# A change to a kernel

A Trainium2 kernel in raw Bass. Each change is traced through the code before it is run; then its result is given, and at the end why.

## The inputs

From the reference program:

~~~python
kernel_name = 'mk_xattn_seq_d2_seqx_r8_ae75f2'
~~~

The reference program's inputs, by name, type and shape:

~~~text
x: float32 [4, 256, 256]
ctx_2048: float32 [4, 256, 256]
mask_1x1xSxS2_fc1: float32 [1, 1, 256, 256]
mask_Bx1xSxS2_ff1: float32 [4, 1, 256, 256]
L0_xattn_ln1_s: float32 [256]
L0_xattn_ln1_b: float32 [256]
L0_xattn_w_qkv: float32 [256, 768]
L0_xattn_b_qkv: float32 [768]
L0_xattn_w_ao: float32 [256, 256]
L0_xattn_b_ao: float32 [256]
L0_xattn_ln2_s: float32 [256]
L0_xattn_ln2_b: float32 [256]
L0_xattn_w_q: float32 [256, 256]
L0_xattn_b_q: float32 [256]
L0_xattn_w_kv: float32 [256, 512]
L0_xattn_b_kv: float32 [512]
L0_xattn_w_co: float32 [256, 256]
L0_xattn_b_co: float32 [256]
L0_xattn_ln3_s: float32 [256]
L0_xattn_ln3_b: float32 [256]
L0_xattn_w1: float32 [256, 1024]
L0_xattn_b1: float32 [1024]
L0_xattn_w2: float32 [1024, 256]
L0_xattn_b2: float32 [256]
L1_xattn_ln1_scale: float32 [256]
L1_xattn_ln1_offset: float32 [256]
L1_xattn_wq1: float32 [256, 2048]
L1_xattn_bq1: float32 [2048]
L1_xattn_wk1: float32 [256, 2048]
L1_xattn_bk1: float32 [2048]
L1_xattn_wv1: float32 [256, 2048]
L1_xattn_bv1: float32 [2048]
L1_xattn_wo1: float32 [2048, 256]
L1_xattn_bo1: float32 [256]
L1_xattn_bias_k1: float32 [1, 1, 16, 128]
L1_xattn_bias_v1: float32 [1, 1, 16, 128]
L1_xattn_ln2_scale: float32 [256]
L1_xattn_ln2_offset: float32 [256]
L1_xattn_wq2: float32 [256, 2048]
L1_xattn_bq2: float32 [2048]
L1_xattn_wk2: float32 [256, 2048]
L1_xattn_bk2: float32 [2048]
L1_xattn_wv2: float32 [256, 2048]
L1_xattn_bv2: float32 [2048]
L1_xattn_wo2: float32 [2048, 256]
L1_xattn_bo2: float32 [256]
L1_xattn_bias_k2: float32 [1, 1, 16, 128]
L1_xattn_bias_v2: float32 [1, 1, 16, 128]
L1_xattn_ln_mlp_scale: float32 [256]
L1_xattn_ln_mlp_offset: float32 [256]
L1_xattn_w_fc1: float32 [256, 1024]
L1_xattn_b_fc1: float32 [1024]
L1_xattn_w_fc2: float32 [1024, 256]
L1_xattn_b_fc2: float32 [256]
~~~

## The kernel

This version passes the check below. Parts that the changes do not touch are left out, as marked.

~~~python
from contextlib import ExitStack
import concourse.bass as bass
import concourse.mybir as mybir
P = 128
B, S, D = 4, 256, 256
TOK = B * S
NT = TOK // P
KD = D // P
QT = S // P
H0, HD0 = 16, 16
H1, HD1 = 16, 128
FF = 1024
# ... lines 13 to 19 left out
HG = P // HD0
TURN_LAG, PV_LAG = 3, 4
# ... lines 22 to 24 left out
for _name, _n in (("ln1_s", 2), ("ln1_b", 2), ("bq_s", 2), ("bk_s", 2), ("bv_s", 2), ("ln2_s", 2), ("ln2_b", 2),
                  ("bq_c", 2), ("bk_c", 2), ("bv_c", 2), ("ln3_s", 2), ("ln3_b", 2), ("b1", 8),
# ... lines 27 to 32 left out
def build(nc, x_in, enc_in, mask_self, mask_cross, consts, vec_in, row_in, w_qkv_in, w_ao_in, w_q_in, w_kv_in,
# ... lines 34 to 39 left out
    with ExitStack() as ctx:
        def sb(name, shape, dt=f32):
            return in_turn.enter_context(nc.sbuf_tensor(name, shape, dt))
        def sem(name):
            return ctx.enter_context(nc.semaphore(name))
        in_turn = ctx
        x_acc = sb("x_acc", [P, NT, D])
        encT = sb("encT", [P, KD, TOK], f32)
        encTh = sb("encTh", [P, KD, TOK], f32r)
        encTl = sb("encTl", [P, KD, TOK], f32r)
        const = sb("const", [P, P + HG])
        ident = const[:, 0:P]
        head_rows = [const[:, P + j:P + j + 1] for j in range(HG)]
        vec = sb("vec", [P, NVEC])
# ... lines 54 to 59 stand in the diff
        rstd = sb("rstd", [P, NT])
        xn = sb("xn", [P, NT, D])
        w_up = sb("w_up", [P, KD, FF])
        w_down = sb("w_down", [P, NF, D])
        hT = sb("hT", [P, KD, TOK])
        raw_qk = [sb(f"raw_qk{i}", [P, 2, KD, HD1]) for i in range(2)]
        raw_v = sb("raw_v", [P, KD, 2 * HD1])
        raw_o = sb("raw_o", [P, 2, D])
        raw_vb = sb("raw_vb", [P, 2, 2 * HD1])
        bkh = sb("bkh", [P, PH * H1], f32r)
# ... lines 70 to 72 left out
        in_turn.close()
        in_turn = ctx
        ch = sb("ch", [P, 2, TOK], f32r)
        cl = sb("cl", [P, 2, TOK], f32r)
        first = ExitStack()
        in_turn = first
        w_qkv = sb("w_qkv", [P, KD, 3 * D])
        w_ao = sb("w_ao", [P, KD, D])
        w_q = sb("w_q", [P, KD, D])
        w_kv = sb("w_kv", [P, KD, 2 * D])
# ... lines 83 to 92 stand in the diff
        umin = sb("umin", [P, 2, QT])
        p0 = [sb(f"p0_{i}", [P, QT, S]) for i in range(2)]
# ... lines 95 to 101 stand in the diff
        hTh = sb("hTh", [P, KD, TOK], f32r)
        hTl = sb("hTl", [P, KD, TOK], f32r)
        wqk_h = [sb(f"wqk_h{i}", [P, 2, KD, HD1], f32r) for i in range(2)]
        wqk_l = [sb(f"wqk_l{i}", [P, 2, KD, HD1], f32r) for i in range(2)]
        wv_h = sb("wv_h", [P, KD, 2 * HD1], f32r)
        wv_l = sb("wv_l", [P, KD, 2 * HD1], f32r)
        wo_h = sb("wo_h", [P, 2, D], f32r)
        wo_l = sb("wo_l", [P, 2, D], f32r)
        v_bias = sb("v_bias", [P, 2 * HD1])
        qh = sb("qh", [P, 2, TOK], f32r)
# ... lines 112 to 125 left out
        bank = [ctx.enter_context(nc.psum_tensor(f"bank{i}", [P, CH], f32)) for i in range(8)]
        d_x, d_enc, d_const, d_vec, d_row = sem("d_x"), sem("d_enc"), sem("d_const"), sem("d_vec"), sem("d_row")
        d_m, d_w0, d_up = sem("d_m"), sem("d_w0"), sem("d_up")
        d_up2 = sem("d_up2")
        d_qk = [sem("d_qk0"), sem("d_qk1")]
        d_v, d_o, d_vb, d_out = sem("d_v"), sem("d_o"), sem("d_vb"), sem("d_out")
        init = sem("init")
        enc_mm, enc_ev = sem("enc_mm"), sem("enc_ev")
        enc_hi, enc_lo = sem("enc_hi"), sem("enc_lo")
        ln_st, ln_mv, ln_eps, ln_rstd, ln_xn = (sem(n) for n in ("ln_st", "ln_mv", "ln_eps", "ln_rstd", "ln_xn"))
        ln_mm, ln_ev = sem("ln_mm"), sem("ln_ev")
        hsp = sem("hsp")
        a_encb, a_mask = sem("a_encb"), sem("a_mask")
# ... lines 139 to 144 stand in the diff
        g_mm, g_hi, g_lo = sem("g_mm"), sem("g_hi"), sem("g_lo")
        v_mm, v_t, v_hi, v_lo = sem("v_mm"), sem("v_t"), sem("v_hi"), sem("v_lo")
        s_mm, s_max, s_nm, s_exp, s_rs, s_pn = (sem(n) for n in ("s_mm", "s_max", "s_nm", "s_exp", "s_rs", "s_pn"))
        t_mm, t_hi, t_lo = sem("t_mm"), sem("t_hi"), sem("t_lo")
        pv_mm, c_hi, c_lo = sem("pv_mm"), sem("c_hi"), sem("c_lo")
        o_mm, o_x = sem("o_mm"), sem("o_x")
        PAST = 4
        def start_counts(eng, *signals):
            for signal in signals:
                eng.sem_inc(signal, PAST)
        def col(name, i=0):
            return vec[:, ds(VEC[name] + i, 1)]
# ... lines 157 to 162 left out
        def before(a, kind, b):
            return (0, B - 1) if isinstance(a, int) and a == B else (kind, b - 1)
# ... lines 165 to 186 left out
        def _(sp):
# ... lines 188 to 190 left out
            for wt, src in ((w_qkv, w_qkv_in), (w_ao, w_ao_in), (w_q, w_q_in), (w_kv, w_kv_in), (w_co, w_co_in)):
                sp.dma_start(wt[:, :, :], src.rearrange("(k p) n -> p k n", p=P)).then_inc(d_w0, 16)
# ... lines 193 to 195 left out
            def load_pair(n, first):
                for i in range(2):
# ... lines 198 to 201 left out
                    if i == 0:
# ... lines 203 to 208 left out
                        sp.dma_start(raw_vb[:, :, :], vb_in[ds(n, 1)].rearrange(
                            "a (c m) -> a c m", c=2).to_broadcast([P, 2, 2 * HD1])).then_inc(d_vb, 16)
# ... lines 211 to 230 left out
                sp.dma_start(out[2 * j * P:(2 * j + 2) * P, :].rearrange("(t p) d -> p t d", p=P),
                             x_acc[:, 2 * j:2 * j + 2, :]).then_inc(d_out, 16)
            sp.wait_ge(d_out, 16 * (NT // 2))
        @block.gpsimd
        def _(pool):
            count_reg = pool.alloc_register()
            other_reg = pool.alloc_register()
            start_counts(pool, v_lo)
            pool.dma_start(const[:, :], consts).then_inc(d_const, 16)
            pool.dma_start(vec[:, :], vec_in).then_inc(d_vec, 16)
# ... lines 241 to 247 stand in the diff
                               ALU.mult, ALU.mult).then_inc(init, 1)
            pool.wait_ge(init, 4)
            pool.tensor_tensor(bkl[:, :], vec[:, VEC["bias_k"]:VEC["bias_k"] + PH * H1], bkh[:, :],
                               ALU.subtract).then_inc(init, 1)
            def layer_norm(call):
                c, t0, n, _ = call
                count = held(pool, count_reg, t0 + n)
                pool.wait_ge(init, 3)
                pool.wait_ge(ln_mv, count)
                pool.tensor_scalar(var_eps[:, 0:n], mean_var[:, 0:n, 1], 1.0, EPS, ALU.mult,
                                   ALU.add).then_inc(ln_eps, 1)
# ... lines 259 to 262 left out
            def key_rows(g, h, unit):
                if h % HG == 0:
                    count = held(pool, count_reg, unit + 1)
                else:
                    count = None
                if isinstance(g, int) and g < 4:
                    used = None
                else:
                    used = held(pool, other_reg, g - 3)
                pool.wait_ge(init, 3)
                if count is not None:
# ... lines 274 to 281 stand in the diff
                pool.wait_ge(init, 3)
                pool.wait_ge(a_rs, count)
                if turned is not None:
                    pool.wait_ge(a_tmm, turned)
                for t in range(QT):
                    pool.tensor_scalar(pn0[h % 4][:, t, :], p0[h % 2][:, t, :], rsum0[:, h % 4, t:t + 1], 1.0,
                                       ALU.mult, ALU.mult).then_inc(a_pn, 1)
            def attention0(a, kind, b, first, next):
                g = a * H0
                if first:
# ... lines 292 to 294 left out
                for s in range(H0):
                    if s + 2 < H0:
                        key_rows(g + s + 2, s + 2, a * 2 + (s + 2) // HG)
                    elif next is not None:
                        key_rows(g + s + 2, s + 2 - H0, a * 2 + 2)
                    if s >= 1:
                        normalise(g + s - 1, s - 1)
                    elif not first:
                        normalise(g - 1, H0 - 1)
                    if s == 5 and next is not None:
                        layer_norm(ln_l0(a + 1, 0))
                        if next[0] == 1:
                            pool.wait_ge(a_vmm, a * 2 + 2)
                            pool.tensor_copy(encb[:, :, :], encT[:, :, ds(next[1] * S, S)]).then_inc(a_encb, 1)
                if next is None:
                    normalise(g + H0 - 1, H0 - 1)
            all_l0(attention0)(pool)
            pool.tensor_scalar(encTh[:, :, :], encT[:, :, :], 1.0, 1.0, ALU.mult, ALU.mult).then_inc(enc_hi, 1)
            pool.wait_ge(enc_hi, 1)
            pool.tensor_tensor(encTl[:, :, :], encT[:, :, :], encTh[:, :, :], ALU.subtract).then_inc(enc_lo, 1)
            layer_norm(LN_MLP0)
            def split_lo(lo, raw, hi, s):
                pool.tensor_tensor(lo, raw, hi, ALU.subtract).then_inc(s, 1)
# ... lines 318 to 330 left out
            def key_bias(n, c, scores_done):
                count = held(pool, count_reg, PAST + scores_done)
                pool.wait_ge(init, 3)
                pool.wait_ge(s_mm, count)
                for dst, src in ((kh, bkh), (kl, bkl)):
                    pool.tensor_copy(dst[:, :, 2 * c:2 * c + 2, S:SP], src[:, ds(n * 2, 2)].unsqueeze(
                        2).unsqueeze(3).to_broadcast([P, 2, 2, 2])).then_inc(kb, 1)
            def norm(g, s):
                count = held(pool, count_reg, g + 1)
                turned = held(pool, other_reg, PAST + g - 1)
                pool.wait_ge(init, 3)
                pool.wait_ge(t_mm, turned)
                pool.wait_ge(s_rs, count)
                for t in range(QT):
                    pool.tensor_scalar(pn[s % 2][:, t, :], pr[s % 4][:, t, 0:S], rs[:, s % 4, t:t + 1], 1.0,
                                       ALU.mult, ALU.mult).then_inc(s_pn, 1)
            def value_lo(n, j):
                pool.wait_ge(v_hi, n * 4 + j + 1)
                pool.tensor_tensor(vl[:, 2 * j:2 * j + 2, :], vt[j % 2][:, :, :], vh[:, 2 * j:2 * j + 2, :],
                                   ALU.subtract).then_inc(v_lo, 1)
# ... lines 351 to 386 left out
                layer_norm(ln_l1(ph))
                value_lo(n0, 0)
                value_lo(n0, 1)
                pair(n0, True, False)
                with pool.Fori(1, PAIRS - 1) as p:
                    pair(n0 + p, False, False)
                pair(n0 + (PAIRS - 1), False, True)
            layer_norm(LN_MLP1)
        @block.scalar
# ... lines 396 to 401 stand in the diff
                for j in range(n // 2):
                    count = held(act, count_reg, t0 // 2 + j + 1)
                    act.wait_ge(d_vec, 16)
                    act.wait_ge(ln_mm, count)
# ... lines 406 to 422 stand in the diff
                act.activation(ct0[:, m, :], bank[4 + m][:, 0:S], ACT.Identity,
                               bias=col(("bv_s", "bv_c")[kind], m), scale=1.0).then_inc(a_cev, 1)
            def attention0(a, kind, b, first, next):
                g = a * H0
                def normed(a, kind):
                    names = (("ln1_s", "ln1_b"), ("ln2_s", "ln2_b"))[kind]
                    ln_out(ln_l0(a, 0), hb, lambda k: col(names[0], k), lambda k: col(names[1], k))
                def pt(g, h):
# ... lines 431 to 450 stand in the diff
                        vals((a * 2 + 1, 1))
                        if not first:
# ... lines 453 to 458 stand in the diff
                        context((a * 2, 0), kind)
                        if next is not None:
                            vals((a * 2 + 2, 0))
                if next is None:
                    for s in range(TURN_LAG):
                        pt(g + H0 + s - TURN_LAG, H0 + s - TURN_LAG)
                    context((a * 2 + 1, 1), kind)
            for j in range(NT // 2):
                act.wait_ge(enc_mm, j + 1)
                for k in range(KD):
                    act.activation(encT[:, k, 2 * j * P:(2 * j + 2) * P], bank[j % 2][:, k * S:(k + 1) * S],
                                   ACT.Copy).then_inc(enc_ev, 1)
            all_l0(attention0)(act)
            def mlp(call, m, func, scale, offset, bias):
                ln_out(call, hT, scale, offset)
                for c in range(TOK // CH):
                    for f in range(NF):
                        act.wait_ge(m_up, (2 * m + c) * NF + f + 1)
                        act.activation(gelu[:, f, :], bank[f % 4][:, :], func, bias=bias(f),
                                       scale=1.0).then_inc(m_gelu, 1)
            mlp(LN_MLP0, 0, ACT.Gelu_apprx_tanh, lambda k: col("ln3_s", k), lambda k: col("ln3_b", k),
                lambda f: col("b1", f))
            def proj_hi(n, i, turn=None):
                grp, head = n * 8 + (i if turn is None else turn), n * 2 + group_head(i)
# ... lines 483 to 486 left out
                if group_is_key(i):
                    act.activation(kh[:, hh, 2 * c:2 * c + 2, 0:S], bank[6][:, :].rearrange(
                        "p (b s) -> p b s", b=2), ACT.Identity, bias=col("bk", head), scale=1.0).then_inc(g_hi, 1)
                else:
                    act.activation(qh[:, hh, c * CH:(c + 1) * CH], bank[6][:, :], ACT.Identity,
                                   bias=col("bq", head), scale=1.0).then_inc(g_hi, 1)
            def split_hi(hi, raw, loaded, count, s):
                act.wait_ge(loaded, count)
                act.activation(hi, raw, ACT.Copy).then_inc(s, 1)
# ... lines 496 to 504 left out
            def value_hi(n, j):
                act.wait_ge(v_t, PAST + n * 4 + j + 1)
                act.activation(vh[:, 2 * j:2 * j + 2, :], vt[j % 2][:, :, :], ACT.Copy).then_inc(v_hi, 1)
            def pt_hi(g, s):
                act.wait_ge(t_mm, PAST + g + 1)
                act.activation(pth[s % 2][:, :, :], bank[4][:, :], ACT.Copy).then_inc(t_hi, 1)
            def ctx_hi(g, s, n):
# ... lines 512 to 515 left out
                act.activation(ch[:, hh, b * S:(b + 1) * S], bank[5][:, 0:S], ACT.Identity,
                               bias=col("bias_v", n * 2 + hh), scale=1.0).then_inc(c_hi, 1)
            def exps(g, s):
                act.wait_ge(s_nm, g + 1)
                for t in range(QT):
                    act.activation(pr[s % 4][:, t, :], bank[2 * (s % 2) + t][:, 0:S + 1], ACT.Exp,
                                   bias=nm[:, s % 4, t:t + 1], scale=float(HD1) ** -0.5,
# ... lines 523 to 555 left out
            with act.Fori(0, PH) as ph:
# ... lines 557 to 565 left out
                ln_out(ln_l1(ph), hT, lambda k: col("lnx_s", ph * 2 + k), lambda k: col("lnx_b", ph * 2 + k))
                act.wait_ge(ln_ev, ln_l1(ph)[1] + NT)
                act.activation(hTh[:, :, :], hT[:, :, :], ACT.Copy).then_inc(hsp, 1)
# ... lines 569 to 582 left out
            mlp(LN_MLP1, 1, ACT.Gelu, lambda k: col("lnm_s", k), lambda k: col("lnm_b", k),
                lambda f: col("b_fc1", f))
        @block.vector
        def _(dve):
# ... lines 587 to 599 left out
            def ln_rows(call):
                c, t0, n, x0 = call
                dve.wait_ge(ln_rstd, c + 1)
                for t in range(n):
                    if t == 0 and not (isinstance(c, int) and c == 0):
                        dve.wait_ge(ln_mm, t0 // 2)
                    dve.tensor_scalar(xn[:, t, :], x_acc[:, ds(x0 + t, 1), :].rearrange("p a d -> p (a d)"),
                                      mean_var[:, t, 0:1], rstd[:, t:t + 1], ALU.subtract,
                                      ALU.mult).then_inc(ln_xn, 1)
            def layer_norm(call):
                ln_stats(call)
# ... lines 611 to 619 stand in the diff
                    used = held(dve, other_reg, a * (2 * H0))
                    dve.wait_ge(d_x, 16)
                    dve.wait_ge(a_u, used)
                    dve.wait_ge(d_m, loaded)
                else:
                    dve.wait_ge(d_m, 16)
                dve.tensor_copy(msk[:, :, :], msk_next[:, :, :]).then_inc(a_mask, 1)
                dve.tensor_scalar(pen[:, :, :], msk_next[:, :, :], -MASKED, MASKED, ALU.mult,
                                  ALU.add).then_inc(a_mask, 1)
                dve.wait_ge(a_mask, i * 2 + 2)
            def add_out0(a, b):
                dve.wait_ge(a_omm, a + 1)
                xs = x_acc[:, ds(b * QT, QT), :]
                dve.tensor_tensor(xs, xs, bank[7][:, :].rearrange("p (t d) -> p t d", t=QT), ALU.add).then_inc(a_x, 1)
            def row_sums(g, h):
                dve.wait_ge(a_p, g * 2 + 2)
                dve.reciprocal(rsum0[:, h % 4, :], psum0[:, h % 4, :]).then_inc(a_rs, 1)
            def attention0(a, kind, b, first, next):
# ... lines 638 to 648 stand in the diff
                    if s >= 1 or not first:
                        row_sums(g - 1, (s - 1) % H0)
                    count = held(dve, count_reg, g + 1)
                    used = None if isinstance(g, int) and g < 2 else held(dve, other_reg, g * 2 - 2)
                    dve.wait_ge(a_mask, 2)
                    if used is not None:
                        dve.wait_ge(a_p, used)
                    dve.wait_ge(a_t, count)
# ... lines 657 to 664 stand in the diff
                            dve.wait_ge(d_x, 16)
                            dve.wait_ge(a_x, count)
                        ln_stats(ln_l0(a + 1, next[1]))
                    if s == 6 and next is not None:
# ... lines 669 to 678 stand in the diff
            dve.wait_ge(d_vec, 16)
            dve.wait_ge(d_const, 16)
            dve.wait_ge(enc_mm, NT // 2)
            all_l0(attention0)(dve)
            def mlp(call, m):
                layer_norm(call)
                for c in range(TOK // CH):
                    for j in range(2):
                        g = 2 * (2 * m + c) + j
                        dve.wait_ge(m_down, g + 1)
                        xs = x_acc[:, 4 * c + 2 * j:4 * c + 2 * j + 2, :]
                        dve.tensor_tensor(xs, xs, bank[4 + j][:, :].rearrange("p (t d) -> p t d", t=2),
                                          ALU.add).then_inc(m_x, 1)
            mlp(LN_MLP0, 0)
            dve.wait_ge(m_x, NT // 2)
            def proj_lo(n, i, turn=None):
                head, hh, c = n * 2 + group_head(i), group_head(i), i // 4
                dve.wait_ge(g_hi, n * 8 + (i if turn is None else turn) + 1)
                if group_is_key(i):
                    dve.scalar_tensor_tensor(out=kl[:, hh, 2 * c:2 * c + 2, 0:S],
                                             in0=bank[6][:, :].rearrange("p (b s) -> p b s", b=2),
                                             scalar=col("bk", head), in1=kh[:, hh, 2 * c:2 * c + 2, 0:S],
                                             op0=ALU.add, op1=ALU.subtract).then_inc(g_lo, 1)
                else:
                    dve.scalar_tensor_tensor(out=ql[:, hh, c * CH:(c + 1) * CH], in0=bank[6][:, :],
                                             scalar=col("bq", head), in1=qh[:, hh, c * CH:(c + 1) * CH],
                                             op0=ALU.add, op1=ALU.subtract).then_inc(g_lo, 1)
            def pt_lo(g, s):
                dve.wait_ge(t_hi, g + 1)
                dve.tensor_tensor(ptl[s % 2][:, :, :].rearrange("p t k -> p (t k)"), bank[4][:, :],
                                  pth[s % 2][:, :, :].rearrange("p t k -> p (t k)"), ALU.subtract).then_inc(t_lo, 1)
            def ctx_lo(g, s, n):
                hh, b = s % 2, s // 2
                dve.wait_ge(c_hi, g + 1)
                dve.scalar_tensor_tensor(out=cl[:, hh, b * S:(b + 1) * S], in0=bank[5][:, 0:S],
                                         scalar=col("bias_v", n * 2 + hh), in1=ch[:, hh, b * S:(b + 1) * S],
                                         op0=ALU.add, op1=ALU.subtract).then_inc(c_lo, 1)
            def row_max(g, s):
# ... lines 717 to 721 left out
                dve.tensor_scalar(nm[:, s % 4, :], mx[:, s % 4, :], -float(HD1) ** -0.5, None,
                                  ALU.mult).then_inc(s_nm, 1)
# ... lines 724 to 726 left out
            def values(n, j):
# ... lines 728 to 730 left out
                dve.tensor_tensor(vt[j % 2][:, :, :], bank[7][:, :].rearrange("p (t m) -> p t m", t=2),
                                  v_bias[:, :].unsqueeze(1).to_broadcast([P, 2, 2 * HD1]), ALU.add).then_inc(v_t, 1)
            def add_out(n, j):
                dve.wait_ge(o_mm, PAST + n * 4 + j + 1)
                xs = x_acc[:, 2 * j:2 * j + 2, :]
                dve.tensor_tensor(xs, xs, bank[7][:, :].rearrange("p (t d) -> p t d", t=2),
                                  ALU.add).then_inc(o_x, 1)
# ... lines 738 to 763 left out
            with dve.Fori(0, PH) as ph:
# ... lines 765 to 772 left out
                dve.tensor_tensor(hTl[:, :, :], hT[:, :, :], hTh[:, :, :], ALU.subtract).then_inc(hsp, 1)
# ... lines 774 to 787 left out
                ctx_lo(g + 7, 7, n)
                for j in range(1, B):
                    add_out(n, j)
                dve.wait_ge(o_x, PAST + (n0 + PAIRS) * 4)
            mlp(LN_MLP1, 1)
        @block.tensor
        def _(pe):
            count_reg = pe.alloc_register()
            other_reg = pe.alloc_register()
# ... lines 797 to 802 stand in the diff
                        last = pe.transpose(bank[bk][:, k * S + t * P:k * S + (t + 1) * P],
                                            src[:, 2 * j + t, k * P:(k + 1) * P], ident)
                last.then_inc(signal, 1)
            for j in range(NT // 2):
                if j >= 2:
                    pe.wait_ge(enc_ev, 2 * (j - 1))
                transposes(xn, j, j % 2, enc_mm)
            def layer_norm(call):
                _, t0, n, _ = call
# ... lines 812 to 816 left out
            def mm_bias(dst, r, first=True):
                pe.matmul(dst, ones[0:1, :], row[0:1, ds(r, 1), :].rearrange("p a d -> p (a d)"),
                          start=first, stop=False)
            def source(kind):
                return ((w_qkv, D, 2 * D, hb), (w_kv, 0, D, encb))[kind]
            def queries(unit, kind):
                u, m = unit
                wq = (w_qkv, w_q)[kind]
                for k in range(KD):
                    last = pe.matmul(bank[7 - m][:, 0:S], wq[:, k, m * P:(m + 1) * P], hb[:, k, :],
                                     start=(k == 0), stop=(k == KD - 1))
                last.then_inc(a_qmm, 1)
            def keys(unit, kind):
                u, m = unit
                w, koff, _, src = source(kind)
                for k in range(KD):
                    last = pe.matmul(bank[6 + m][:, 0:S], w[:, k, koff + m * P:koff + (m + 1) * P], src[:, k, :],
                                     start=(k == 0), stop=(k == KD - 1))
                last.then_inc(a_kmm, 1)
            def vals(unit, kind):
                u, m = unit
                w, _, voff, src = source(kind)
                for t in range(QT):
                    for k in range(KD):
                        last = pe.matmul(bank[7 - m][:, t * P:(t + 1) * P], src[:, k, t * P:(t + 1) * P],
                                         w[:, k, voff + m * P:voff + (m + 1) * P], start=(k == 0), stop=(k == KD - 1))
                last.then_inc(a_vmm, 1)
            def scores0(a, s):
# ... lines 845 to 856 stand in the diff
                if not (isinstance(g, int) and g < 2):
                    pe.wait_ge(a_tev, g - 1)
                for kt in range(QT):
                    for t in range(QT):
                        last = pe.transpose(bank[2 + h % 2][:, kt * S + t * P:kt * S + (t + 1) * P],
                                            pn0[h % 4][:, t, kt * P:(kt + 1) * P], ident)
                last.then_inc(a_tmm, 1)
            def pv0(a, h):
                g, m, j = a * H0 + h, h // HG, h % HG
                if j == 0:
                    pe.wait_ge(a_vev, a * 4 + 2 * m + 2)
                    if not (isinstance(a, int) and a == 0):
                        pe.wait_ge(a_cev, a * 2 + m - 1)
# ... lines 870 to 879 stand in the diff
                    pe.wait_ge(a_cev, a * 2 + 2)
                    if not (isinstance(a, int) and a == 0):
                        pe.wait_ge(a_x, a)
                mm_bias(bank[7][:, t * D:(t + 1) * D], kind)
                for k in range(KD):
                    last = pe.matmul(bank[7][:, t * D:(t + 1) * D], ct0[:, k, t * P:(t + 1) * P],
                                     (w_ao, w_co)[kind][:, k, :], start=False, stop=(k == KD - 1))
                if t == QT - 1:
                    last.then_inc(a_omm, 1)
            def attention0(a, kind, b, first, next):
                if first:
                    layer_norm(ln_l0(0, 0))
                    pe.wait_ge(ln_ev, 2)
                    queries((0, 0), 0)
                    keys((0, 0), 0)
                    pe.wait_ge(a_qev, 1)
                    vals((0, 0), 0)
                for s in range(H0):
                    scores0(a, s)
                    if s >= TURN_LAG:
                        turn0(a * H0 + s - TURN_LAG, s - TURN_LAG)
                    elif not first:
                        turn0(a * H0 + s - TURN_LAG, s - TURN_LAG + H0)
                    if s >= PV_LAG:
                        pv0(a, s - PV_LAG)
                    elif not first:
                        pv0(a - 1, s - PV_LAG + H0)
                    if s == 1:
                        queries((a * 2 + 1, 1), kind)
                    if s == 2:
                        pe.wait_ge(a_vev, a * 4 + 2)
                        keys((a * 2 + 1, 1), kind)
                    if s == 3:
                        pe.wait_ge(a_qev, a * 2 + 2)
                        vals((a * 2 + 1, 1), kind)
                    if s == 5:
                        pe.wait_ge(a_kev, a * 2 + 2)
                    if s in (5, 6) and not first:
                        out0(a - 1, before(a, kind, b)[0], s - 5)
                    if next is not None:
                        if s == 7:
                            pe.wait_ge(a_vev, a * 4 + 4)
                            layer_norm(ln_l0(a + 1, 0))
                        if s == 9:
# ... lines 924 to 926 left out
                            queries((a * 2 + 2, 0), next[0])
                        if s == 10:
                            if next[0] == 1:
                                pe.wait_ge(a_encb, a - (B - 2))
                            keys((a * 2 + 2, 0), next[0])
                        if s == 12:
                            pe.wait_ge(a_qev, a * 2 + 3)
                            vals((a * 2 + 2, 0), next[0])
                if next is None:
                    for s in range(H0, H0 + PV_LAG):
                        if s - TURN_LAG < H0:
                            turn0(a * H0 + s - TURN_LAG, s - TURN_LAG)
                        pv0(a, s - PV_LAG)
                    for t in range(QT):
                        out0(a, kind, t)
# ... lines 942 to 947 stand in the diff
                pe.wait_ge(ln_ev, call[1] + NT)
                for c in range(TOK // CH):
                    for f in range(NF):
                        n = (2 * m + c) * NF + f
                        if c > 0 or f >= 4:
                            pe.wait_ge(m_gelu, n - 3)
                        for k in range(KD):
                            last = pe.matmul(bank[f % 4][:, :], w_up[:, k, f * P:(f + 1) * P],
                                             hT[:, k, c * CH:(c + 1) * CH], start=(k == 0), stop=(k == KD - 1))
                        last.then_inc(m_up, 1)
                    pe.wait_ge(m_gelu, (2 * m + c + 1) * NF)
                    for j in range(2):
                        if c > 0:
                            pe.wait_ge(m_x, 2 * (2 * m + c) + j - 1)
                        for t in range(2):
                            dst = bank[4 + j][:, t * D:(t + 1) * D]
                            mm_bias(dst, bias_row)
                            for f in range(NF):
                                last = pe.matmul(dst, gelu[:, f, (2 * j + t) * P:(2 * j + t + 1) * P], w_down[:, f, :],
                                                 start=False, stop=(f == NF - 1))
# ... lines 968 to 977 stand in the diff
                for k in range(KD):
                    last = mm3(bank[6][:, :], wqk_h[hh][:, w, k, :], wqk_l[hh][:, w, k, :],
                               src_h[:, k, c * CH:(c + 1) * CH], src_l[:, k, c * CH:(c + 1) * CH],
                               k == 0, k == KD - 1)
                last.then_inc(g_mm, 1)
            def scores(g, s):
                hh, b = s % 2, s // 2
                pe.wait_ge(s_exp, PAST + g * 2 - 2)
                for t in range(QT):
                    at = b * S + t * P
                    last = mm3(bank[2 * (s % 2) + t][:, 0:SP], qh[:, hh, at:at + P], ql[:, hh, at:at + P],
                               kh[:, hh, b, :], kl[:, hh, b, :], True, True)
                last.then_inc(s_mm, 1)
            def turn(g, s):
                pe.wait_ge(t_lo, PAST + g)
                pe.wait_ge(s_pn, g * 2 + 2)
                for kt in range(QT):
                    for t in range(QT):
                        last = pe.transpose(bank[4][:, kt * S + t * P:kt * S + (t + 1) * P],
                                            pn[s % 2][:, t, kt * P:(kt + 1) * P], ident)
                last.then_inc(t_mm, 1)
            def pv(g, s, n):
# ... lines 1000 to 1004 left out
                for kt in range(QT):
                    last = mm3(bank[5][:, 0:S], vh[:, 2 * b + kt, hh * P:(hh + 1) * P],
                               vl[:, 2 * b + kt, hh * P:(hh + 1) * P], pth[s % 2][:, kt, :], ptl[s % 2][:, kt, :],
                               kt == 0, kt == QT - 1)
                last.then_inc(pv_mm, 1)
            def values(n, j, free, count):
                pe.wait_ge(free, PAST + count)
                for t in range(2):
                    at = (2 * j + t) * P
                    for k in range(KD):
                        last = mm3(bank[7][:, t * S:(t + 1) * S], encTh[:, k, at:at + P],
                                   encTl[:, k, at:at + P], wv_h[:, k, :], wv_l[:, k, :], k == 0, k == KD - 1)
                last.then_inc(v_mm, 1)
            def attn_out(n, j, free, count, bias_row=None):
# ... lines 1019 to 1023 left out
                for t in range(2):
                    at = (2 * j + t) * P
                    dst = bank[7][:, t * D:(t + 1) * D]
                    if bias_row is not None:
                        mm_bias(dst, bias_row)
                    for hh in range(2):
                        last = mm3(dst, ch[:, hh, at:at + P], cl[:, hh, at:at + P], wo_h[:, hh, :],
                                   wo_l[:, hh, :], bias_row is None and hh == 0, hh == 1)
# ... lines 1032 to 1122 left out
def kernel(**inputs):
# ... lines 1124 to 1133 left out
    packs = {
        "ln1_s": L0["ln1_s"], "ln1_b": L0["ln1_b"], "bq_s": bqkv[:D], "bk_s": bqkv[D:2 * D], "bv_s": bqkv[2 * D:],
        "ln2_s": L0["ln2_s"], "ln2_b": L0["ln2_b"], "bq_c": L0["b_q"], "bk_c": bkv[:D], "bv_c": bkv[D:],
# ... lines 1137 to 1146 left out
    rows_of = _np.arange(P)[:, None] // HD0 == _np.arange(HG)[None]
# ... lines 1148 to 1168 left out
    for name, v in feeds.items():
        v = _np.ascontiguousarray(v)
        arrays[f"in_{name}"] = v
        args.append(nc.dram_tensor(f"in_{name}", v.shape, _mybir.dt.from_np(v.dtype), kind="ExternalInput").ap())
    out = nc.dram_tensor("out_x", (TOK, D), _mybir.dt.float32, kind="ExternalOutput").ap()
# ... lines 1174 to 1176 left out
~~~

## The check

Each version is built for the chip and then run in the instruction-level simulator with its race detector on. The run must end, and the outputs must be finite and agree with the reference within bounds. A version can fail by a data race, a semaphore race, a deadlock, NaN or inf, wrong values, a read of memory that it has not written, or a refusal by the build. The simulator fills memory that was never written with NaN and refuses most reads of bytes that still belong to an earlier tile.

## Change 1, to the kernel above

~~~diff
--- before.py
+++ after.py
@@ -54,6 +54,7 @@
         row = sb("row", [1, len(ROWS), D])
         ones = sb("ones", [1, P])
         neg_half = sb("neg_half", [P, NT])
+        zeros = sb("zeros", [P, 1])
         stats = sb("stats", [P, NT, 6])
         mean_var = sb("mean_var", [P, NT, 2])
         var_eps = sb("var_eps", [P, NT])
@@ -83,10 +84,12 @@
         w_co = sb("w_co", [P, KD, D])
         hb = sb("hb", [P, KD, S])
         encb = sb("encb", [P, KD, S])
-        q0 = sb("q0", [P, KD, S])
-        kx = sb("kx", [P, KD, S])
-        kp = [sb(f"kp{i}", [P, S]) for i in range(4)]
-        v0 = sb("v0", [P, QT, H0, HD0 + P])
+        q0h, q0l = sb("q0h", [P, KD, S], f32r), sb("q0l", [P, KD, S], f32r)
+        kxh, kxl = sb("kxh", [P, KD, S], f32r), sb("kxl", [P, KD, S], f32r)
+        kph = [sb(f"kph{i}", [P, S], f32r) for i in range(4)]
+        kpl = [sb(f"kpl{i}", [P, S], f32r) for i in range(4)]
+        v0h = sb("v0h", [P, QT, H0, HD0 + P], f32r)
+        v0l = sb("v0l", [P, QT, H0, HD0 + P], f32r)
         msk_next, msk, pen = sb("msk_next", [P, QT, S]), sb("msk", [P, QT, S]), sb("pen", [P, QT, S])
         tm = [sb(f"tm{i}", [P, QT, S]) for i in range(2)]
         um = [sb(f"um{i}", [P, QT, S]) for i in range(2)]
@@ -95,7 +98,8 @@
         psum0 = sb("psum0", [P, 4, QT])
         rsum0 = sb("rsum0", [P, 4, QT])
         pn0 = [sb(f"pn0_{i}", [P, QT, S]) for i in range(4)]
-        pt0 = [sb(f"pt0_{i}", [P, QT, S]) for i in range(2)]
+        pt0h = [sb(f"pt0h{i}", [P, QT, S], f32r) for i in range(2)]
+        pt0l = [sb(f"pt0l{i}", [P, QT, S], f32r) for i in range(2)]
         ct0 = sb("ct0", [P, KD, S])
         first.close()
         in_turn = ctx
@@ -139,6 +143,8 @@
         a_qmm, a_qev, a_kmm, a_kev, a_vmm, a_vev = (sem(n) for n in ("a_qmm", "a_qev", "a_kmm", "a_kev", "a_vmm", "a_vev"))
         a_kp, a_s, a_t, a_u, a_p, a_rs, a_pn, a_tmm, a_tev, a_pv, a_cev = (sem(n) for n in (
             "a_kp", "a_s", "a_t", "a_u", "a_p", "a_rs", "a_pn", "a_tmm", "a_tev", "a_pv", "a_cev"))
+        a_qhi, a_khi, a_vhi, a_thi = (sem(n) for n in ("a_qhi", "a_khi", "a_vhi", "a_thi"))
+        a_zero = sem("a_zero")
         a_omm, a_x = sem("a_omm"), sem("a_x")
         m_up, m_gelu, m_down, m_x = (sem(n) for n in ("m_up", "m_gelu", "m_down", "m_x"))
         w_qk, w_v, w_o, w_vb, kb = (sem(n) for n in ("w_qk", "w_v", "w_o", "w_vb", "kb"))
@@ -241,7 +247,7 @@
             pool.dma_start(row[:, :, :], row_in).then_inc(d_row, 16)
             pool.memset(ones[:, :], 1.0).then_inc(init, 1)
             pool.memset(neg_half[:, :], -0.5).then_inc(init, 1)
-            pool.memset(v0[:, :, :, HD0:HD0 + P], 0.0).then_inc(init, 1)
+            pool.memset(zeros[:, :], 0.0).then_inc(init, 1)
             pool.wait_ge(init, 3)
             pool.wait_ge(d_vec, 16)
             pool.tensor_scalar(bkh[:, :], vec[:, VEC["bias_k"]:VEC["bias_k"] + PH * H1], 1.0, 1.0,
@@ -274,8 +280,9 @@
                     pool.wait_ge(a_kev, count)
                 if used is not None:
                     pool.wait_ge(a_s, used)
-                pool.tensor_scalar(kp[h % 4][:, :], kx[:, h // HG, :], head_rows[h % HG], 1.0, ALU.mult,
-                                   ALU.mult).then_inc(a_kp, 1)
+                for dst, src in ((kph, kxh), (kpl, kxl)):
+                    pool.tensor_scalar(dst[h % 4][:, :], src[:, h // HG, :], head_rows[h % HG],
+                                       -float(HD0) ** -0.5, ALU.mult, ALU.mult).then_inc(a_kp, 1)
             def normalise(g, h):
                 count = held(pool, count_reg, g + 1)
                 turned = None if isinstance(g, int) and g < 4 else held(pool, other_reg, g - 3)
@@ -396,6 +403,10 @@
         def _(act):
             count_reg = act.alloc_register()
             start_counts(act, s_exp)
+            act.wait_ge(init, 3)
+            for t in (v0h, v0l):
+                act.activation(t[:, :, :, HD0:HD0 + P], zeros[:, 0:1].unsqueeze(2).unsqueeze(3).to_broadcast(
+                    [P, QT, H0, P]), ACT.Copy).then_inc(a_zero, 1)
             act.wait_ge(d_vec, 16)
             def ln_out(call, dst, scale, offset):
                 _, t0, n, _ = call
@@ -406,17 +417,22 @@
                     for k in range(KD):
                         act.activation(dst[:, k, 2 * j * P:(2 * j + 2) * P], bank[6 + j % 2][:, k * S:(k + 1) * S],
                                        ACT.Identity, bias=offset(k), scale=scale(k)).then_inc(ln_ev, 1)
+            def queries(unit, kind):
+                u, m = unit
+                act.wait_ge(a_qmm, u + 1)
+                act.activation(q0h[:, m, :], bank[7 - m][:, 0:S], ACT.Identity,
+                               bias=col(("bq_s", "bq_c")[kind], m), scale=1.0).then_inc(a_qhi, 1)
             def keys(unit, kind):
                 u, m = unit
                 act.wait_ge(a_kmm, u + 1)
-                act.activation(kx[:, m, :], bank[6 + m][:, 0:S], ACT.Identity,
-                               bias=col(("bk_s", "bk_c")[kind], m), scale=1.0).then_inc(a_kev, 1)
+                act.activation(kxh[:, m, :], bank[6 + m][:, 0:S], ACT.Identity,
+                               bias=col(("bk_s", "bk_c")[kind], m), scale=1.0).then_inc(a_khi, 1)
             def vals(unit):
                 u, m = unit
                 act.wait_ge(a_vmm, u + 1)
                 for t in range(QT):
-                    act.activation(v0[:, t, m * HG:(m + 1) * HG, 0:HD0], bank[7 - m][:, t * P:(t + 1) * P].rearrange(
-                        "p (h d) -> p h d", h=HG), ACT.Copy).then_inc(a_vev, 1)
+                    act.activation(v0h[:, t, m * HG:(m + 1) * HG, 0:HD0], bank[7 - m][:, t * P:(t + 1) * P].rearrange(
+                        "p (h d) -> p h d", h=HG), ACT.Copy).then_inc(a_vhi, 1)
             def context(unit, kind):
                 u, m = unit
                 act.wait_ge(a_pv, u * HG + HG)
@@ -431,20 +447,23 @@
                     act.wait_ge(a_tmm, g + 1)
                     if not (isinstance(g, int) and g < 2):
                         act.wait_ge(a_pv, g - 1)
-                    act.activation(pt0[h % 2][:, :, :], bank[2 + h % 2][:, :], ACT.Copy).then_inc(a_tev, 1)
+                    act.activation(pt0h[h % 2][:, :, :], bank[2 + h % 2][:, :], ACT.Copy).then_inc(a_thi, 1)
                 if first:
                     normed(0, 0)
+                    queries((0, 0), 0)
                     keys((0, 0), 0)
                     vals((0, 0))
                 for s in range(H0):
+                    if s >= TURN_LAG or not first:
+                        pt(g + s - TURN_LAG, (s - TURN_LAG) % H0)
                     act.wait_ge(a_u, (g + s) * 2 + 2)
                     if not (isinstance(g, int) and g + s < 2):
                         act.wait_ge(a_pn, (g + s) * 2 - 2)
                     for t in range(QT):
                         act.activation(p0[s % 2][:, t, :], um[s % 2][:, t, :], ACT.Exp, bias=umin[:, s % 2, t:t + 1],
                                        scale=-1.0, accum_out=psum0[:, s % 4, t:t + 1]).then_inc(a_p, 1)
-                    if s >= TURN_LAG or not first:
-                        pt(g + s - TURN_LAG, (s - TURN_LAG) % H0)
+                    if s == 1:
+                        queries((a * 2 + 1, 1), kind)
                     if s == 2:
                         keys((a * 2 + 1, 1), kind)
                     if s == 4:
@@ -453,6 +472,8 @@
                             context((a * 2 - 1, 1), before(a, kind, b)[0])
                     if s == 7 and next is not None:
                         normed(a + 1, next[0])
+                    if s == 9 and next is not None:
+                        queries((a * 2 + 2, 0), next[0])
                     if s == 10 and next is not None:
                         keys((a * 2 + 2, 0), next[0])
                     if s == 12:
@@ -611,9 +632,25 @@
                 ln_rows(call)
             def queries(unit, kind):
                 u, m = unit
-                dve.wait_ge(a_qmm, u + 1)
-                dve.tensor_scalar(q0[:, m, :], bank[7 - m][:, 0:S], col(("bq_s", "bq_c")[kind], m),
-                                  -float(HD0) ** -0.5, ALU.add, ALU.mult).then_inc(a_qev, 1)
+                dve.wait_ge(a_qhi, u + 1)
+                dve.scalar_tensor_tensor(out=q0l[:, m, :], in0=bank[7 - m][:, 0:S], scalar=col(("bq_s", "bq_c")[kind], m),
+                                         in1=q0h[:, m, :], op0=ALU.add, op1=ALU.subtract).then_inc(a_qev, 1)
+            def keys(unit, kind):
+                u, m = unit
+                dve.wait_ge(a_khi, u + 1)
+                dve.scalar_tensor_tensor(out=kxl[:, m, :], in0=bank[6 + m][:, 0:S], scalar=col(("bk_s", "bk_c")[kind], m),
+                                         in1=kxh[:, m, :], op0=ALU.add, op1=ALU.subtract).then_inc(a_kev, 1)
+            def vals(unit):
+                u, m = unit
+                dve.wait_ge(a_vhi, u * 2 + QT)
+                for t in range(QT):
+                    dve.tensor_tensor(v0l[:, t, m * HG:(m + 1) * HG, 0:HD0], bank[7 - m][:, t * P:(t + 1) * P].rearrange(
+                        "p (h d) -> p h d", h=HG), v0h[:, t, m * HG:(m + 1) * HG, 0:HD0],
+                        ALU.subtract).then_inc(a_vev, 1)
+            def pt(g, h):
+                dve.wait_ge(a_thi, g + 1)
+                dve.tensor_tensor(pt0l[h % 2][:, :, :].rearrange("p t k -> p (t k)"), bank[2 + h % 2][:, :],
+                                  pt0h[h % 2][:, :, :].rearrange("p t k -> p (t k)"), ALU.subtract).then_inc(a_tev, 1)
             def take_mask(i, a):
                 if i > 0:
                     loaded = held(dve, count_reg, i * 16 + 16)
@@ -638,11 +675,25 @@
                 if first:
                     layer_norm(ln_l0(0, 0))
                     queries((0, 0), 0)
+                    keys((0, 0), 0)
+                    vals((0, 0))
                     take_mask(0, 0)
                 elif kind == 1:
                     take_mask(b + 1, a)
                 for s in range(H0):
                     g = a * H0 + s
+                    if s == 2:
+                        queries((a * 2 + 1, 1), kind)
+                    if s == 3:
+                        keys((a * 2 + 1, 1), kind)
+                    if s == 5:
+                        vals((a * 2 + 1, 1))
+                    if s == 10 and next is not None:
+                        queries((a * 2 + 2, 0), next[0])
+                    if s == 11 and next is not None:
+                        keys((a * 2 + 2, 0), next[0])
+                    if s == 13 and next is not None:
+                        vals((a * 2 + 2, 0))
                     dve.wait_ge(a_s, g + 1)
                     dve.tensor_tensor(tm[s % 2][:, :, :].rearrange("p t k -> p (t k)"), bank[s % 2][:, :],
                                       msk[:, :, :].rearrange("p t k -> p (t k)"), ALU.mult).then_inc(a_t, 1)
@@ -657,8 +708,8 @@
                     for t in range(QT):
                         dve.tensor_tensor_reduce(um[s % 2][:, t, :], tm[s % 2][:, t, :], pen[:, t, :], 1.0,
                                                  3.0e38, ALU.add, ALU.min, umin[:, s % 2, t:t + 1]).then_inc(a_u, 1)
-                    if s == 1:
-                        queries((a * 2 + 1, 1), kind)
+                    if s >= TURN_LAG or not first:
+                        pt(g - TURN_LAG, (s - TURN_LAG) % H0)
                     if s == 4 and next is not None:
                         if next[0] == 1:
                             count = held(dve, count_reg, a - 2)
@@ -669,10 +720,10 @@
                         ln_rows(ln_l0(a + 1, next[1]))
                     if s == 7 and not first:
                         add_out0(a - 1, before(a, kind, b)[1])
-                    if s == 9 and next is not None:
-                        queries((a * 2 + 2, 0), next[0])
                 if next is None:
                     row_sums(a * H0 + H0 - 1, H0 - 1)
+                    for s in range(H0 - TURN_LAG, H0):
+                        pt(a * H0 + s, s)
                     add_out0(a, b)
                     dve.wait_ge(a_x, a + 1)
             dve.wait_ge(d_x, 16)
@@ -797,6 +848,10 @@
             start_counts(pe, s_mm, g_mm, v_mm, o_mm, pv_mm, t_mm)
             pe.wait_ge(d_const, 16)
             pe.wait_ge(d_enc, 16)
+            def mm3(dst, lh, ll, rh, rl, start, stop):
+                pe.matmul(dst, lh, rh, start=start, stop=False)
+                pe.matmul(dst, ll, rh, start=False, stop=False)
+                return pe.matmul(dst, lh, rl, start=False, stop=stop)
             def transposes(src, j, bk, signal):
                 for k in range(KD):
                     for t in range(2):
@@ -845,12 +900,12 @@
                 g = a * H0 + s
                 if s % HG == 0:
                     pe.wait_ge(a_qev, a * 2 + s // HG + 1)
-                pe.wait_ge(a_kp, g + 1)
+                pe.wait_ge(a_kp, g * 2 + 2)
                 if not (isinstance(g, int) and g < 2):
                     pe.wait_ge(a_t, g - 1)
                 for t in range(QT):
-                    last = pe.matmul(bank[s % 2][:, t * S:(t + 1) * S], q0[:, s // HG, t * P:(t + 1) * P],
-                                     kp[s % 4][:, :], start=True, stop=True)
+                    last = mm3(bank[s % 2][:, t * S:(t + 1) * S], q0h[:, s // HG, t * P:(t + 1) * P],
+                               q0l[:, s // HG, t * P:(t + 1) * P], kph[s % 4][:, :], kpl[s % 4][:, :], True, True)
                 last.then_inc(a_s, 1)
             def turn0(g, h):
                 pe.wait_ge(a_pn, g * 2 + 2)
@@ -870,10 +925,9 @@
                 pe.wait_ge(a_tev, g + 1)
                 at = h * (HD0 + P) - j * HD0
                 for kt in range(QT):
-                    last = pe.matmul(bank[4 + m][:, 0:S],
-                                     v0[:, kt, :, :].rearrange("p h d -> p (h d)")[:, at:at + P],
-                                     pt0[h % 2][:, kt, :], start=(j == 0 and kt == 0),
-                                     stop=(j == HG - 1 and kt == QT - 1))
+                    vals_h, vals_l = (v[:, kt, :, :].rearrange("p h d -> p (h d)")[:, at:at + P] for v in (v0h, v0l))
+                    last = mm3(bank[4 + m][:, 0:S], vals_h, vals_l, pt0h[h % 2][:, kt, :], pt0l[h % 2][:, kt, :],
+                               j == 0 and kt == 0, j == HG - 1 and kt == QT - 1)
                 last.then_inc(a_pv, 1)
             def out0(a, kind, t):
                 if t == 0:
@@ -942,6 +996,7 @@
             pe.wait_ge(d_w0, 5 * 16)
             pe.wait_ge(d_row, 16)
             pe.wait_ge(init, 3)
+            pe.wait_ge(a_zero, 2)
             all_l0(attention0)(pe)
             def mlp(call, m, bias_row):
                 layer_norm(call)
@@ -968,10 +1023,6 @@
                         last.then_inc(m_down, 1)
             pe.wait_ge(d_up, 32)
             mlp(LN_MLP0, 0, 2)
-            def mm3(dst, lh, ll, rh, rl, start, stop):
-                pe.matmul(dst, lh, rh, start=start, stop=False)
-                pe.matmul(dst, ll, rh, start=False, stop=False)
-                return pe.matmul(dst, lh, rl, start=False, stop=stop)
             def proj(n, i):
                 hh, c, w = group_head(i), i // 4, int(group_is_key(i))
                 src_h, src_l = ((hTh, hTl), (encTh, encTl))[w]
~~~

### Trace

1. The diff by hunk.
- Buffers: new `zeros` [P,1] f32. `q0`, `kx`, `kp[4]`, `v0`, `pt0[2]` each become an f32r h/l pair in the `first` scope.
- Semaphores: new `a_qhi`, `a_khi`, `a_vhi`, `a_thi`, `a_zero`.
- Pool: memsets `zeros` instead of the `v0` pad. `key_rows` writes `kph` and `kpl`, carries the scale, increments `a_kp` twice.
- ACT: fills the `v0h`/`v0l` pads (`a_zero`), gains `queries`; keys, vals, pt signal the hi semaphores; `pt` moves ahead of the exps.
- DVE: writes `q0l`, `kxl`, `v0l`, `pt0l` from banks 6, 7, 2, 3, still increments `a_qev` and now also `a_kev`, `a_vev`, `a_tev`; inside the trips it calls `queries`, `keys` and `vals` at s = 2, 3, 5, 10, 11, 13, and `pt` in the trips plus a tail.
- PE: `mm3` moves up, used in `scores0` and `pv0`; `a_kp` wait doubles; waits `a_zero >= 2`.

2. Space. Growth per partition: q 2 KiB, kx 2, kp 4, pt0 4, v0 2·16·144·4 = 18,432 B, about 30 KiB, all in `first`. Persistent printed buffers: x_acc, encT, encTh, encTl, xn, w_up, w_down, hT, ch, cl at 8 KiB = 80, raw_* about 8, `row` some KiB. `first`: weights 6+2+2+4+2 = 16, hb and encb 4, q/kx 8, kp 8, v0 36, masks 6, tm/um/p0 12, pn0 8, pt0 8, ct0 2 = 108 KiB. Sum near 200 KiB of about 208. Lines 70 to 72 and the sizes of `vec` and `row` are left out, so a byte total cannot be formed; the fit is open.

3. Operands. Every f32r buffer is written by an engine instruction, none by memset. `zeros` is written under `init`, and ACT waits `init >= 3`, Pool's third increment. Each DVE instruction has one PSUM tensor input; the Trainium skill, PSUM — Partial Sum Buffer, allows one and does not count pointer scalars. On the step-0 broadcast read of `zeros` and on f32r matmul shapes, the Trainium skill does not say.

4. Arithmetic. Old: (q+bq)·(−0.25)·masked k. New: the −0.25 sits on the key side, a power of two, so `kph` and `kpl` scale exactly. `mm3` gives hh + lh + hl, dropping only lo·lo. Pads of both `v0h` and `v0l` are zero before PE passes `a_zero >= 2`. At h = 15, `at` = 2160 − 112 = 2048, end 2176 ≤ 2304. In `pv0` only the first matmul of j = 0, kt = 0 has start, so bank 4+m accumulates as one group.

5. Counts. `a_kp`: g = 0 waits 2, g = 127 waits 256, both writes of head g. `a_vhi`: two per unit, wait u·2+2. `a_vev`: still two per unit, matching `a * 4 + 2 * m + 2`. `a_thi`, `a_tev`: one per head; for a = 0 DVE runs pt 0..12, the next attention's s = 0..2 runs 13..15, the tail covers the last three.

6. PSUM sharing between ACT and DVE. DVE reads bank 7−m after `a_qhi >= u+1`, bank 6+m after `a_khi`, after `a_vhi` for vals, bank 2+h%2 after `a_thi >= g+1`. ACT's read has completed each time, so no collision arises within a pair.

7. Bank 6 in order, unit u = 2a+1 first. PE queries at s=1: does anything still read it? The last reader is DVE `keys(2a, 0)`; `scores0(a,0)` waits `a_kp >= 2g+2`, and Pool's key row waited `a_kev >= 2a+1`. Closed through Pool. PE vals at s=3 waits `a_qev >= 2a+2`, DVE's, the last reader. The layer norm transposes at s=7 wait `a_vev >= 4a+4`. PE keys at s=10 follow ACT's `ln_out`; that wait lies in lines 924 to 926, left out and unchanged.

8. Bank 7. PE keys at s=2 wait `a_vev >= 4a+2`, DVE's vals of unit 2a. `out0` follows `pe.wait_ge(a_kev, a * 2 + 2)`. Queries at s=9 follow `add_out0` under the left-out lines. Vals at s=12 wait `a_qev >= 2a+3`. For a = 0, `pe.wait_ge(a_qev, 1)` guards vals(0,0). All name the DVE signal, which implies ACT's.

9. Overwrites of SBUF pairs. `q0h[:,1]` is written after `a_qmm`, later in PE order than the earlier attention's scores; matmuls finish in program order per the Trainium skill, TensorE: Matmul & The Clock Gate. `q0h[:,0]` at s=9 follows scores s=7. `kxh[:,0]` at s=10: Pool's last read is key row h=7, covered by PE's `a_kp` wait at s=7 before keys. `kxh[:,1]` at s=2: read last for h=15 of a−1, waited at that s=15. `v0h` m=0 at s=12: last `pv0` h=7 at s=11 precedes PE vals. m=1 at s=3: does `pv0(a-1, 15)` precede? At s=3 < PV_LAG it is issued before `vals` in the same trip, so `a_vmm` covers it.

10. `pt0l[h%2]`: DVE has no wait on `a_pv`. It waits `a_thi >= g+1`, and ACT's copy waited `a_pv >= g-1`, so pv g−2 has finished reading. `pt0h` overwrite against DVE's read of g−2: pv g−2 waited `a_tev >= g-1`. Banks 2/3: `turn0` waits `a_tev >= g-1`. The chain is transitive and holds.

11. Same-engine neighbours. DVE's two vals write disjoint t. Apart from `vec`, DVE lo ops read only ACT and PE output. The removed DVE waits on `a_qmm` reappear on ACT. DVE's read of `vec` follows `dve.wait_ge(d_vec, 16)`. ACT's pad fill touches columns 16..143, its vals 0..15.

12. Deadlock, trip s, head G = g+s. ACT pt(G−3) needs PE turn(G−3), issued after scores(G). That needs `a_t >= G-1` (DVE trip s−2), `a_pn` of G−3 (Pool, needing `a_rs`, DVE trip s−2 after ACT exp G−3), `a_tev` of G−5 (DVE trip s−2). None depends on ACT trip s. DVE pt(G−3) ends trip s, needing only ACT's trip start. PE `pv0(G-4)` needs DVE's end of trip s−1.

13. The inserted calls. DVE queries at s=2 need ACT's end of trip 1: DVE's `a_u` of trip 1 and PE's s=1, both earlier. PE s=3 waits on it after `pv0`, which needs DVE trip 2's end; consistent. DVE keys at s=3 need ACT trip 2 and PE s=2. DVE vals at s=5 need ACT s=4. ACT `context(2a-1)` needs pv(a−1,15), PE s=3. Pool waits `a_kev >= 2a+2` at its s=6 and `2a+3` at s=14, after DVE s=3 and s=11. PE's `out0` at s=5, `a_vev` at s=7 and next s=2 are met by DVE s=5 and s=13. Start: DVE `vals((0,0))` needs PE vals, which needs DVE `queries`, issued earlier.

14. Tail, a = 7. DVE `row_sums(127)` precedes pt 125..127; turn 127 needs Pool's last `normalise`, which needs that sum; ACT's tail pt precedes `context`; `add_out0` follows. No cycle. Release of `first`: all new reads precede `a_omm`, as DVE's last pt gates pv 127.

15. Weighing. No certain fault was found. The open item is SBUF space near the limit, with a possible builder objection to the broadcast fill behind it. The riskiest new access is DVE's write of `pt0l`, closed by `dve.wait_ge(a_thi, g + 1)` together with ACT's `act.wait_ge(a_pv, g - 1)`. The forecast is a pass.

Verdict before the run: it passes the check (chance of passing: 66 in 100).

### Result

The version passed the check.

## Why change 1 passed

A near version failed with a data race:

~~~text
PsumBankConflict: PSUM bank conflict (core 0): DVE READ(bank7) and the earlier Activation READ(bank7) both use PSUM bank 7, partitions 0-31, and nothing orders them: the earlier instruction is Activation instruction #16 and engine DVE is only synchronized with Activation instructions through #15.
Prior Instruction I-1798 : ACT Activation out=[dt.float32r@v0h_set+2304:[[4608, 128], [144, 8], [1, 16]]] in=[dt.float32@bank7_set+128:[[512, 128], [1, 128]], 0, 1, 0] func=ActivationFunctionType.Copy  update:S[a_vhi]++1
[cut]
~~~

From that version to this one:

~~~diff
--- before.py
+++ after.py
@@ -643,6 +643,6 @@
             def vals(unit):
                 u, m = unit
+                dve.wait_ge(a_vhi, u * 2 + QT)
                 for t in range(QT):
-                    dve.wait_ge(a_vhi, u * 2 + t + 1)
                     dve.tensor_tensor(v0l[:, t, m * HG:(m + 1) * HG, 0:HD0], bank[7 - m][:, t * P:(t + 1) * P].rearrange(
                         "p (h d) -> p h d", h=HG), v0h[:, t, m * HG:(m + 1) * HG, 0:HD0],
~~~

The riskiest place is the new double evacuation of PSUM: ACT writes the high part and DVE the low part from the same bank. The rule comes from the Trainium skill, PSUM — Partial Sum Buffer: two engines on one bank and quadrant at once collide, read against read and at disjoint columns too. The message applies the same rule.

In `vals` both halves, t = 0 and t = 1, lie in `bank[7 - m]`, and ACT increments `a_vhi` once per half. The line `dve.wait_ge(a_vhi, u * 2 + QT)` holds both DVE reads until both ACT copies are complete.

The near version waited `u * 2 + t + 1` inside the loop, so its t = 0 read waited for one copy only. I-1798 reads `bank7_set+128` and writes `v0h_set+2304` (16·144): t = 1, m = 0. ACT's printed order gives 2 pad fills, 8 encoder copies, 2 from `ln_out`, `queries` and `keys`, then `vals((0, 0))` as #15 and #16. DVE was synchronized through #15 only. The DVE instruction is cut from the message, but the code fixes it: DVE's `queries((0, 0), 0)` read of bank 7 precedes PE's `vals` through `a_qev`, and the t = 1 subtraction waited for #16, which leaves the t = 0 subtraction.

`queries`, `keys` and `pt` have one ACT read per bank use, so one count covers each. A run on the chip: not run.

The trace in hindsight. Steps 5 and 6 decided it: the `a_vhi` wait u·2+2 and ACT's reads complete before DVE's. Step 15 ranked `pt0l` riskiest; the near version failed in `vals`.

Step 2, "raw_* about 8": 4 + 2 + 2 + 2 = 10 KiB. Step 13, "`out0` at s=5 ... met by DVE s=5 and s=13": its `a_kev >= 2a+2` comes from DVE `keys` at s = 3. Step 12, "pt(G−3) ends trip s": `ln_stats`, `ln_rows` or `add_out0` can follow at s = 4, 6, 7.

Steps 7 (keys, s = 10) and 8 (queries, s = 9) rested on left-out lines. The pass settles the SBUF fit and the build's acceptance of the broadcast fill.

To carry over. When a change makes ACT and DVE both read one PSUM bank for a high/low split, check that the second engine's first read waits for the count of the first engine's last read of that bank, not only for the columns it needs.
